# A change to a kernel

A Trainium2 kernel in raw Bass. Each change is traced through the code before it is run; then its result is given, and at the end why.

## The inputs

The reference program's inputs, by name, type and shape:

~~~text
x: float32 [8192, 128]
adj: int32 [8192, 8192]
L1_gnn_W: float32 [128, 128]
L1_gnn_a: float32 [256, 1]
L2_gnn_W: float32 [128, 128]
L2_gnn_a: float32 [256, 1]
L3_gnn_W: float32 [128, 128]
L3_gnn_a: float32 [256]
~~~

## The kernel

This version passes the check below. Parts that the changes do not touch are left out, as marked.

~~~python
from contextlib import ExitStack
import concourse.bass as bass
from concourse import mybir
F32 = mybir.dt.float32
BF16 = mybir.dt.bfloat16
FP8 = mybir.dt.float8e4
I32 = mybir.dt.int32
U32 = mybir.dt.uint32
U8 = mybir.dt.uint8
ALU = mybir.AluOpType
ACT = mybir.ActivationFunctionType
AXX = mybir.AxisListType.X
P = 128
N = 8192
F = 128
T = N // P
HALF = N // 2
WORD = 16
WPG = P // WORD
COLS = WPG + 1
HG = T // 2
NW = N // WORD
# ... lines 23 to 31 left out
CI = 512
NC = N // CI
TC = CI // P
TRB = 8
HT = HALF // P // TRB
# ... lines 37 to 40 left out
QJ = T // 4
# ... lines 42 to 44 left out
WR = 4
AR = 4
EXPO_AT = 46
def hold(eng, sem, value):
    eng.wait_ge(sem, value)
    if not isinstance(value, int):
        eng.sem_inc(SPARE[0], 1)
# ... lines 52 to 67 left out
    def __init__(self, eng, sem, base=0):
        self.eng, self.sem, self.base, self.n = eng, sem, base, 0
# ... lines 70 to 78 left out
    def __init__(self, eng, sem, start=0):
        self.eng, self.sem, self.n = eng, sem, 0
        self.reg = eng.alloc_register(f"tally_{sem.name}")
        eng.reg_mov(self.reg, start)
    def wait(self, n=1):
        self.eng.reg_add(self.reg, self.reg, n)
        hold(self.eng, self.sem, self.reg)
    def did(self, ins):
        self.n += 1
        ins.then_inc(self.sem, 1)
    def settle(self):
        n, self.n = self.n, 0
        self.wait(n)
    def do(self, ins):
        self.did(ins)
        self.settle()
def neighbour_max(nc, x, adj, mask_t, x_ext, nm, deg, consts):
    ident_b, powers, code_no = consts
    with ExitStack() as ctx:
        sb = lambda n, s, d: ctx.enter_context(nc.sbuf_tensor(n, s, d))
# ... lines 99 to 105 stand in the diff
        high = sb("high", [P, NW], F32)
        keys = sb("keys", [P, NW + (DEEP - 1) * MORE], F32)
        many = sb("many", [P, MORE], F32)
        many_no = sb("many_no", [P, MORE], I32)
        many_high = sb("many_high", [P, MORE], F32)
        srt = sb("srt", [P, SRT], F32)
        bit = sb("bit", [P, SRT], I32)
        base = sb("base", [P, SRT], I32)
        pad = sb("pad", [P, SRT], F32)
        junk = sb("junk", [P, T], F32)
        idx = sb("idx", [P, 2, SRT], U32)
        part = sb("part", [P, GROUPS + T // 8, F], F32)
        need = sb("need", [P, 2, 4], BF16)
        need_i = sb("need_i", [1, 2, 4], I32)
        pen = sb("pen", [P, 2, T], BF16)
        pen_t = sb("pen_t", [T, 2, P], BF16)
        counts = sb("counts", [P, T], F32)
# ... lines 123 to 125 left out
        missed = sb("missed", [P, 1], F32)
        missed_all = sb("missed_all", [P, 1], F32)
        flag = sb("flag", [P, 1], I32)
        ones = sb("ones", [P, 1], BF16)
        tp = [ctx.enter_context(nc.psum_tensor(f"tp{i}", [P, TRB, P], BF16)) for i in range(2)]
        tally_ps = ctx.enter_context(nc.psum_tensor("tally_ps", [P, 2, CI], F32))
        tally = tally_ps[:, :, 0:HG * COLS].rearrange("p b (g c) -> p b g c", c=COLS)
        cnt, code_ps = tally[:, :, :, WPG], tally[:, :, :, 0:WPG]
        pen_ps = tp[0][0:T, 0, :]
        need_ps = tp[0][0:1, 1, 0:8].bitcast(F32)
        sums = [ctx.enter_context(nc.psum_tensor(f"sums{i}", [P, 8, F], F32)) for i in range(2)]
        x_in = sem("x_in")
        x_copied = sem("x_copied")
        split = sem("split")
        low_ready = sem("low_ready")
        low_in = sem("low_in")
        adj_in = [sem("adj_in0"), sem("adj_in1")]
# ... lines 143 to 149 stand in the diff
        need_made = sem("need_made")
        need_in = sem("need_in")
        pen_turned = sem("pen_turned")
        pen_in = sem("pen_in")
        sums_ready = sem("sums_ready")
        sums_used = sem("sums_used")
        dve_step = sem("dve_step")
        idx_ready = sem("idx_ready")
        gathered = [sem(f"gathered{g}") for g in range(SURE)]
        blanked = sem("blanked")
        rest_ready = sem("rest_ready")
        ring_used = sem("ring_used")
        missed_ready = sem("missed_ready")
        missed_shared = sem("missed_shared")
        flag_ready = sem("flag_ready")
        fb_adj = sem("fb_adj")
        fb_adj_used = sem("fb_adj_used")
        fb_x = sem("fb_x")
        fb_step = sem("fb_step")
# ... lines 169 to 177 stand in the diff
            for h in range(2):
                sp.dma_start(adjb[:, h, :], adj[0:P, h * HALF:(h + 1) * HALF]).then_inc(adj_in[h], 16)
            with sp.Fori(1, T) as t:
                for h in range(2):
                    hold(sp, mask_ready, t * 2 - 1 + h)
                    sp.dma_start(adjb[:, h, :], adj[bass.ds(t * P, P), h * HALF:(h + 1) * HALF]).then_inc(adj_in[h], 16)
            sp.wait_ge(flag_ready, 1)
            more = sp.value_load(flag[0:1, 0:1], min_val=0, max_val=1)
            with sp.If(more != 0):
                with sp.Fori(0, T) as t:
                    hold(sp, fb_adj_used, t + 1)
                    sp.dma_start(adjb[:, :, :].rearrange("p h n -> p (h n)"), adj[bass.ds(t * P, P), :]).then_inc(fb_adj, 16)
                    with sp.Fori(0, N // FJ) as s:
                        hold(sp, fb_step, (t * (N // FJ) + s) * 3 + 1)
                        sp.dma_start(
                            xb, x[bass.ds(s * FJ, FJ), :].rearrange("j f -> (j f)").partition_broadcast(P),
                        ).then_inc(fb_x, 16)
        @block.gpsimd
        def _(pool):
            pool.dma_start(x_ext[0:N, :], x).then_inc(x_copied, 16)
            pool.wait_ge(low_ready, 1)
            pool.dma_start(x_ext[N:N + 1, :], part[0:1, 0, :]).then_inc(low_in, 16)
# ... lines 200 to 203 left out
            pool.sem_inc(blanked, 1)
            def gather(k, g, done):
                for s in range(FIRST[g], FIRST[g] + SIZES[g]):
                    pool.indirect_dma_start(ring[:, s, :], None, x_ext,
                                            bass.IndirectOffsetOnAxis(ap=idx[:, k, s:s + 1], axis=0)).then_inc(done, 16)
            def rest_in():
                extra.wait(0)
                blanks.wait(0)
                pool.sem_inc(rest_ready, 1)
# ... lines 213 to 220 left out
                for g in range(SURE, GROUPS):
                    hold(pool, ring_used, t * GROUPS + g + 1)
                    rows = pool.value_load(need_i[0:1, k, g - SURE:g - SURE + 1], min_val=0, max_val=P)
                    with pool.If(rows != 0):
                        gather(k, g, low_in)
                        pool.reg_add(extra.reg, extra.reg, 16 * SIZES[g])
                    with pool.If(rows == 0):
                        nc.gpsimd.memset(ring[:, FIRST[g]:FIRST[g] + SIZES[g], :], -BIG).then_inc(blanked, 1)
                        pool.reg_add(blanks.reg, blanks.reg, 1)
            tile(0, 0, True)
            with pool.Fori(0, T // 2 - 1) as it:
                tile(it * 2 + 1, 1)
                tile(it * 2 + 2, 0)
            tile(T - 1, 1)
            rest_in()
            pool.wait_ge(missed_ready, 1)
            nc.gpsimd.partition_all_reduce(missed_all[:, :], missed[:, :], P, bass.bass_isa.ReduceOp.max).then_inc(missed_shared, 1)
# ... lines 238 to 271 stand in the diff
            pe.wait_ge(split, 5)
            def sum_groups(t, k):
                hold(pe, pen_ready, t + 1)
                hold(pe, need_made, t + 1)
                nc.tensor.matmul(need_ps, ones[:, :], need[:, k % 2, :], start=True, stop=True)
                nc.tensor.transpose(pen_ps, pen[:, k % 2, :], ident_b[:, :]).then_inc(pen_turned, 1)
                pe.wait_ge(pen_in, t + 1)
                for e in range(T // 8):
                    pe.wait_ge(sums_used, t * (T // 8) + e + 1)
                    for half in range(2):
                        g0 = 8 * e + 4 * half
                        nc.tensor.matmul(sums[e % 2][:, 4 * half:4 * half + 4, :].rearrange("p g f -> p (g f)"), pen_t[:, k % 2, :],
# ... lines 284 to 295 stand in the diff
                            pe.wait_ge(evacuated, t * 8 + h * HT + b + 1)
                            for i in range(TRB):
                                j = (b * TRB + i) * P
                                last = nc.tensor.transpose(tp[(h * HT + b) % 2][:, i, :], maskb[:, h, j:j + P], ident_b[:, :])
                            last.then_inc(transposed, 1)
# ... lines 301 to 314 stand in the diff
            dve.sem_inc(sums_used, 2)
            dve.sem_inc(cnt_used, 1)
            steps = Tally(dve, dve_step)
            nc.vector.memset(part[0:1, 0, :], -BIG).then_inc(low_ready, 1)
            steps.do(nc.vector.memset(ones[:, :], 1.0))
            steps.do(nc.vector.memset(need[:, :, :], 0.0))
            dve.wait_ge(x_in, 16)
            for k in range(3):
                nc.vector.tensor_copy(xs[:, k, :, :], nm[:, :, :]).then_inc(split, 1)
                dve.wait_ge(split, 2 * k + 1)
                if k < 2:
                    nc.vector.tensor_tensor(out=nm[:, :, :], in0=nm[:, :, :], in1=xs[:, k, :, :], op=ALU.subtract).then_inc(split, 1)
                    dve.wait_ge(split, 2 * k + 2)
            dve.wait_ge(low_in, 16)
            def single(t, e):
                hold(dve, sums_ready, t * (T // 8) + e + 1)
                nc.vector.tensor_reduce(part[:, GROUPS + e, :], sums[e % 2][:, :, :].rearrange("p g f -> p f g"), axis=AXX,
                                        op=ALU.max).then_inc(sums_used, 1)
            def extract(t, k, first=False):
# ... lines 334 to 344 left out
                nc.vector.tensor_scalar(pen[:, k % 2, :], c, 1.0, -BIG, ALU.not_equal, ALU.mult).then_inc(pen_ready, 1)
                did(nc.vector.tensor_reduce(deg[:, bass.ds(t, 1)], c, axis=AXX, op=ALU.add))
                do(nc.vector.tensor_scalar(several[:, :], c, 2.0, None, ALU.is_ge))
                did(nc.vector.tensor_tensor(out=x.rearrange("p (b g w) -> p b g w", b=2, w=WPG), in0=code_ps,
                                            in1=several[:, :].rearrange("p (b g) -> p b g", b=2).unsqueeze(3).to_broadcast([P, 2, HG, WPG]), op=ALU.mult))
                do(nc.vector.tensor_tensor(out=junk[:, :], in0=several[:, :], in1=c, op=ALU.mult), 0)
                dve.sem_inc(cnt_used, 1)
                did(nc.vector.tensor_reduce(due[:, bass.ds(t, 1)], junk[:, :], axis=AXX, op=ALU.add))
# ... lines 353 to 370 left out
                did(nc.vector.tensor_reduce(found[:, bass.ds(t, 1)], pad[:, 0:SLOTS], axis=AXX, op=ALU.add))
                nc.vector.tensor_copy(need[:, k % 2, 0:GROUPS - SURE], pad[:, FIRST[SURE]:SLOTS:SIZES[-1]]).then_inc(need_made, 1)
                do(nc.vector.tensor_tensor(out=base[:, :], in0=base[:, :], in1=bit[:, :], op=ALU.add))
                do(nc.vector.scalar_tensor_tensor(out=pad[:, :], in0=base[:, :], scalar=-127.0 - N, in1=pad[:, :], op0=ALU.add, op1=ALU.mult))
                do(nc.vector.tensor_scalar(idx[:, k % 2, :], pad[:, :], float(N), None, ALU.add))
                dve.sem_inc(idx_ready, 1)
            def finish(t):
# ... lines 378 to 383 left out
                                            op=ALU.max).then_inc(ring_used, 1)
                hold(dve, ring_used, (t + 2) * GROUPS)
                hold(dve, sums_used, (t + 1) * (T // 8) + 2)
                steps.do(nc.vector.tensor_reduce(nm[:, bass.ds(t, 1), :].rearrange("p o f -> p (o f)"), part[:, :, :].rearrange("p g f -> p f g"),
                                                 axis=AXX, op=ALU.max))
            extract(0, 0, True)
            with dve.Fori(0, T // 2 - 1) as it:
                for k in range(2):
                    extract(it * 2 + k + 1, k + 1)
                    finish(it * 2 + k)
            extract(T - 1, T - 1)
            finish(T - 2)
            for e in range(T // 8):
                single(T - 1, e)
            finish(T - 1)
            steps.do(nc.vector.tensor_tensor(out=due[:, :], in0=due[:, :], in1=found[:, :], op=ALU.not_equal))
            nc.vector.tensor_reduce(missed[:, :], due[:, :], axis=AXX, op=ALU.max).then_inc(missed_ready, 1)
# ... lines 401 to 407 stand in the diff
                dve.sem_inc(fb_step, 1)
                chunks = N // FJ
                with dve.Fori(0, T) as t:
                    hold(dve, fb_adj, (t + 1) * 16)
                    nc.vector.tensor_scalar(lim, adjb[:, :, :].rearrange("p h n -> p (h n)"), 0.0, 2.0, ALU.not_equal, ALU.mult).then_inc(nm_done, 1)
                    hold(dve, nm_done, t * 3 + 1)
                    nc.vector.tensor_scalar(lim, lim, -1.0, BIG, ALU.add, ALU.mult).then_inc(nm_done, 1)
                    nc.vector.memset(part[:, 0, :], -BIG).then_inc(nm_done, 1)
                    hold(dve, nm_done, t * 3 + 3)
                    with dve.Fori(0, chunks) as s:
                        n = (t * chunks + s) * 3 + 1
                        hold(dve, fb_x, (t * chunks + s + 1) * 16)
                        nc.vector.tensor_tensor(
                            out=tmp.rearrange("p (j f) -> p j f", f=F), in0=xb.rearrange("p (j f) -> p j f", f=F),
                            in1=lim[:, bass.ds(s * FJ, FJ)].unsqueeze(2).to_broadcast([P, FJ, F]), op=ALU.min).then_inc(fb_step, 1)
                        hold(dve, fb_step, n + 1)
                        nc.vector.tensor_reduce(part[:, 1, :], tmp.rearrange("p (j f) -> p f j", f=F), axis=AXX, op=ALU.max).then_inc(fb_step, 1)
# ... lines 425 to 427 left out
                    nc.vector.tensor_copy(nm[:, bass.ds(t, 1), :].rearrange("p o f -> p (o f)"), part[:, 0, :]).then_inc(fb_adj_used, 1)
                    hold(dve, fb_adj_used, t + 2)
def first_norm(nc, x, X, deg, has, stats):
    with ExitStack() as ctx:
        sem = SEMS[0]
        bn = ctx.enter_context(nc.sbuf_tensor("bn0", [P, T, 6], F32))
# ... lines 434 to 437 left out
        def _(sp):
            sp.dma_start(xin[:, :, :], x.rearrange("(t p) f -> p t f", p=P)).then_inc(x_in, 16)
        @block.vector
        def _(dve):
            s = Steps(dve, step)
            s.do(nc.vector.tensor_scalar(has[:, :], deg[:, :], 1.0, None, ALU.min))
            s.do(nc.vector.tensor_tensor(out=X[:, :, :], in0=X[:, :, :], in1=has[:, :].unsqueeze(2).to_broadcast([P, T, F]), op=ALU.mult))
# ... lines 445 to 452 left out
def normalise(nc, dve, act_sqrt, sqrt_done, s, X, stats, rstd):
    s.do(nc.vector.tensor_scalar(rstd[:, :], stats[:, :, 1], EPS, None, ALU.add))
    dve.sem_inc(act_sqrt, 1)
# ... lines 456 to 458 left out
    s.do(nc.vector.tensor_tensor(out=X[:, :, :], in0=X[:, :, :], in1=rstd[:, :].unsqueeze(2).to_broadcast([P, T, F]), op=ALU.mult))
def attention_layer(nc, layer, W, a_src, a_dst, mask_t, X, has, stats, rstd, ident, lastrow, nhd, dest):
    cut = layer == 1
    with ExitStack() as ctx:
        sb = lambda n, s, d: ctx.enter_context(nc.sbuf_tensor(f"{n}_{layer}", s, d))
        names = [0]
        def sem(n):
            names[0] += 1
            return SEMS[0](f"{n}_{layer}")
        XT = sb("XT", [P, N], F32)
        GX = sb("GX", [P, T, F], F32)
# ... lines 470 to 479 left out
        E = sb("E", [P, T], F32)
# ... lines 481 to 484 left out
        bn = sb("bn", [P, TC, 6], F32)
        mv = sb("mv", [P, TC, 2], F32)
        banks = [ctx.enter_context(nc.psum_tensor(f"bank{i}_{layer}", [P, 512], F32)) for i in range(8)]
        with ExitStack() as pctx:
# ... lines 489 to 501 left out
            def _(sp):
                sp.dma_start(Wn[:, :], W).then_inc(w_in, 16)
                sp.dma_start(A3[:, 0:1], a_src).then_inc(w_in, 16)
                sp.dma_start(A3[:, 1:2], a_dst).then_inc(w_in, 16)
            @block.gpsimd
            def _(pool):
                pool.wait_ge(dm_sb, 1)
                nc.gpsimd.partition_all_reduce(D[:, :], dm[:, :], P, bass.bass_isa.ReduceOp.max).then_inc(d_all, 1)
            @block.tensor
            def _(pe):
                pe.wait_ge(w_in, 48)
                nc.tensor.transpose(banks[4][:, 0:P], Wn[:, :], ident[:, :]).then_inc(wt_ps, 1)
                pe.wait_ge(wt_sb, 2)
                nc.tensor.matmul(banks[5][:, 0:3], WT[:, :], A3[:, :], start=True, stop=True).then_inc(u_ps, 1)
                if not cut:
                    pe.wait_ge(cm_sb, 1)
                    nc.tensor.matmul(banks[7][:, 0:F], cm[:, :], Wn[:, :], start=True, stop=True).then_inc(wa_ps, 1)
                pe.wait_ge(x_ready, 1)
                for g in range(NG):
                    if g >= 4:
                        pe.wait_ge(ev, g - 3)
                    for k in range(4):
                        last = nc.tensor.transpose(banks[g % 4][:, k * P:(k + 1) * P], X[:, 4 * g + k, :], ident[:, :])
                    last.then_inc(tr, 1)
                pe.wait_ge(u_sb, 2)
                pe.wait_ge(ev, NG)
                for t in range(T):
                    last = nc.tensor.matmul(banks[6][:, 3 * t:3 * t + 3], XT[:, t * P:(t + 1) * P], U3[:, :], start=True, stop=True)
                last.then_inc(sd_ps, 1)
                if not cut:
                    pe.wait_ge(mean_sb, 1)
                    nc.tensor.matmul(banks[4][0:1, 0:F], zc[:, :], Wn[:, :], start=True, stop=True).then_inc(mean_ps, 1)
            @block.scalar
            def _(act):
                act.wait_ge(act_sqrt, 1)
                nc.scalar.activation(rstd[:, :], rstd[:, :], ACT.Sqrt).then_inc(sqrt_done, 1)
                for g in range(NG):
                    act.wait_ge(tr, g + 1)
                    nc.scalar.activation(XT[:, g * CI:(g + 1) * CI], banks[g % 4][:, :], ACT.Copy).then_inc(ev, 1)
                act.wait_ge(nb_sb, 1)
                nc.scalar.activation(E[:, :], sdh[:, :, 1], ACT.Exp, bias=nb[:, 0:1], scale=0.8).then_inc(egb, 1)
# ... lines 543 to 546 left out
            def _(dve):
                s = Steps(dve, step)
                if not cut:
                    s.do(nc.vector.tensor_tensor(out=cm[:, :], in0=ident[:, :], in1=lastrow[:, :], op=ALU.subtract))
                    dve.sem_inc(cm_sb, 1)
                normalise(nc, dve, act_sqrt, sqrt_done, s, X, stats, rstd)
                dve.sem_inc(x_ready, 1)
                nc.vector.memset(A3[:, 2:3], 1.0).then_inc(wt_sb, 1)
                dve.wait_ge(wt_ps, 1)
                nc.vector.tensor_copy(WT[:, :], banks[4][:, 0:P]).then_inc(wt_sb, 1)
                dve.wait_ge(u_ps, 1)
                nc.vector.tensor_copy(U3[:, :], banks[5][:, 0:3]).then_inc(u_sb, 1)
                dve.wait_ge(u_sb, 1)
                nc.vector.tensor_copy(Urep[:, :], U3[:, 0:1].to_broadcast([P, P])).then_inc(u_sb, 1)
                if not cut:
                    dve.wait_ge(wa_ps, 1)
                    s.do(nc.vector.tensor_copy(Wa[:, 0:F], banks[7][:, 0:F]))
                    s.do(nc.vector.tensor_copy(Wa[:, F:F + 1], lastrow[:, 0:1]))
                dve.wait_ge(sd_ps, 1)
                s.do(nc.vector.tensor_copy(sdh[:, :, :].rearrange("p t c -> p (t c)"), banks[6][:, 0:3 * T]))
                nc.vector.tensor_reduce(dm[:, :], sdh[:, :, 1], axis=AXX, op=ALU.max).then_inc(dm_sb, 1)
                dve.wait_ge(d_all, 1)
                for k, r in enumerate((-0.8, -0.2, -1.0)):
                    s.did(nc.vector.tensor_scalar(nb[:, k:k + 1], D[:, :], r, None, ALU.mult))
                s.settle()
                dve.sem_inc(nb_sb, 1)
                if not cut:
                    s.do(nc.vector.tensor_reduce(zc[:, :], XT[:, :], axis=AXX, op=ALU.add))
                    s.do(nc.vector.tensor_scalar(zc[:, :], zc[:, :], 1.0 / N, None, ALU.mult))
                    dve.sem_inc(mean_sb, 1)
                dve.wait_ge(egb, 3 if cut else 2)
                if cut:
                    v = sdh[:, :, 2]
                    s.do(nc.vector.tensor_scalar(v, v, 0.0, None, ALU.not_equal))
                    s.did(nc.vector.tensor_tensor(out=G[:, :], in0=G[:, :], in1=v, op=ALU.mult))
                    s.did(nc.vector.tensor_tensor(out=B[:, :], in0=B[:, :], in1=v, op=ALU.mult))
                    s.settle()
                s.did(nc.vector.tensor_tensor(out=GX[:, :, :], in0=X[:, :, :], in1=G[:, :].unsqueeze(2).to_broadcast([P, T, F]), op=ALU.mult))
                if cut:
                    s.do(nc.vector.memset(dest["tiny"][:, :], TINY))
                    s.do(nc.vector.memset(dest["kg"][:, :, :], 0.0))
                    s.do(nc.vector.memset(dest["km"][:, :, :], 0.0))
                    for src, at, out in ((B, 0, "km"), (G, 3, "km")):
                        s.do(nc.vector.tensor_scalar(rest[:, :], src[:, :], 0.5, None, ALU.mult))
                        for k in range(3):
                            part = dest[out][:, :, at + k]
                            s.do(nc.vector.tensor_copy(part, rest[:, :]))
                            s.do(nc.vector.tensor_tensor(out=rest[:, :], in0=rest[:, :], in1=part, op=ALU.subtract))
                    s.do(nc.vector.tensor_copy(dest["kg"][:, :, 0:3], dest["km"][:, :, 0:3]))
                    s.do(nc.vector.tensor_scalar(dest["kg"][:, :, 3:6], dest["km"][:, :, 3:6], -1.0, None, ALU.mult))
                    s.do(nc.vector.tensor_copy(dest["km"][:, :, 6], v))
                else:
                    s.settle()
                    s.do(nc.vector.tensor_copy(GX[:, :, F - 1], G[:, :]))
                    dve.wait_ge(mean_ps, 1)
# ... lines 602 to 608 stand in the diff
        hp = sb("hp", [P, TC, F], F32)
        ex = num[:, :].rearrange("p (k f) -> p k f", f=F) if cut else sb("ex", [P, TC, F], F32)[:, :, :]
        rd = sb("rd", [P, TC], F32)
        z = sb("z", [P, 1 if cut else 2, CI], F32)
        nhc = None if cut else sb("nhc", [1, 2, CI], F32)
        z_ps, z_made, nh_in = sem("z_ps"), sem("z_made"), [sem("nh_in0"), sem("nh_in1")]
        if cut:
            signs = sb("signs", [P, AR, CI], BF16)
            u = sb("u", [P, 4, CI], BF16)
            den7 = sb("den7", [8, CI], F32)
            den = sb("den", [P, CI], F32)
            tiny = dest["tiny"]
            ratio = sb("ratio", [P, 2, CI], F32)
            theta = sb("theta", [P, 2, CI], F32)
        mask_in = [[sem(f"mask_in{b}{k}") for k in range(4)] for b in range(2)]
        q_ready, q_used, w_made, w_used = sem("q_ready"), sem("q_used"), sem("w_made"), sem("w_used")
        num_ready, num_used, acc_done = sem("num_ready"), sem("num_used"), sem("acc_done")
        post_ps, post_step, post_used, ex_done, mn_done = sem("post_ps"), sem("post_step"), sem("post_used"), sem("ex_done"), sem("mn_done")
        if cut:
            sign_made, low_done, den_made, g_made, g_used, u_made, den_ps, den_sb, rep_ps, chain, ln_done, th_done, rep_used = (
                sem(n) for n in ("sign_made", "low_done", "den_made", "g_made", "g_used", "u_made", "den_ps", "den_sb", "rep_ps", "chain", "ln_done", "th_done", "rep_used"))
# ... lines 630 to 635 stand in the diff
            chunk(0, 0, True)
            with eng.Fori(0, NC // 2 - 1) as it:
                chunk(it * 2 + 1, 1, False)
                chunk(it * 2 + 2, 0, False)
            if say_last:
                chunk(NC - 1, 1, False, True)
            else:
                chunk(NC - 1, 1, False)
            end(NC - 1, 1)
# ... lines 645 to 652 stand in the diff
            with sp.Fori(0, NC // 2 - 1) as it:
                for b in range(2):
                    for k in range(4):
                        hold(sp, w_made, (it * 2 + b) * T + (k + 1) * QJ)
                        load(it * 2 + b + 2, b, k)
        if cut:
            @block.gpsimd
            def _(pool):
                signs_in, chain_steps = Tally(pool, sign_made), Tally(pool, chain)
                def chunk(c, b):
                    for j in range(T):
# ... lines 664 to 670 stand in the diff
                    hold(pool, low_done, c + 1)
                    s.do(nc.gpsimd.tensor_tensor(out=theta[:, b, :], in0=theta[:, b, :], in1=z[:, 0, :], op=ALU.subtract))
                with pool.Fori(0, NC // 2) as it:
                    chunk(it * 2, 0)
                    chunk(it * 2 + 1, 1)
        else:
            @block.gpsimd
            def _(pool):
                def load(c, b):
                    pool.dma_start(nhc[0:1, b, :], nhd[:, bass.ds(c * CI, CI)]).then_inc(nh_in[b], 16)
                for b in range(2):
                    load(b, b)
                with pool.Fori(0, NC // 2 - 1) as it:
                    for b in range(2):
                        hold(pool, post_ps, it * 2 + b + 1)
                        load(it * 2 + b + 2, b)
        @block.tensor
        def _(pe):
            def row_terms(c):
                if cut:
                    pe.wait_ge(rep_used, c + 1)
                nc.tensor.matmul(banks[7][:, :], Urep[:, :], XT[:, bass.ds(c * CI, CI)], start=True, stop=True).then_inc(z_ps, 1)
            def post(c, b):
                if not cut:
                    pe.wait_ge(nh_in[b], (c - b + 2) * 8)
                pe.wait_ge(num_ready, c + 1)
                pe.wait_ge(post_used, c + 1)
                for k in range(TC):
                    out = hb[k // 2]
                    o = (k % 2) * PO
                    lhs = num[:, k * P:(k + 1) * P]
                    if cut:
                        last = nc.tensor.matmul(out[:, o:o + F], lhs, Wn[:, :], start=True, stop=True)
                    else:
                        nc.tensor.matmul(out[:, o:o + F + 1], lhs, Wa[:, :], start=True, stop=False)
                        last = nc.tensor.matmul(out[:, o:o + F + 1], nhc[0:1, b, k * P:(k + 1) * P], mrow[0:1, :], start=False, stop=True)
                last.then_inc(post_ps, 1)
# ... lines 708 to 714 stand in the diff
                for k in range(3):
                    last = nc.tensor.matmul(banks[5 + k][:, :], dest["sel"][0:8, k, :], den7[:, :], start=True, stop=True)
                last.then_inc(rep_ps, 1)
            def chunk(c, b, first, last_chunk=False):
                if first:
                    row_terms(0)
                    if cut:
                        for j in range(T):
                            denominator(0, 0, j)
                        spread(0)
                if cut and not last_chunk:
                    row_terms(c + 1)
                ahead = 0
                for j in range(T):
                    if j == (24 if cut else 8) and not first:
                        post(c - 1, 1 - b)
                    if j == 32 and not last_chunk and not cut:
# ... lines 732 to 739 left out
                    last = nc.tensor.matmul(acc[b][:, :], GX[:, j, :], w[:, j % WR, :], start=(j == 0), stop=(j == T - 1))
                    last.then_inc(w_used, 1)
            w_in_order = Tally(pe, w_made)
            g_in_order = Tally(pe, g_made) if cut else None
            chunks(pe, chunk, post, True)
        @block.scalar
        def _(act):
            def take(c, b):
                hold(act, w_used, WR + (c + 1) * T)
# ... lines 749 to 754 left out
            def chunk(c, b, first):
                hold(act, q_used, c + 1)
                hold(act, z_ps, c + 1)
                nc.scalar.activation(z[:, b, :], banks[7][:, :], ACT.Relu, bias=D[:, 0:1]).then_inc(z_made, 1)
# ... lines 759 to 763 left out
            def row_values(c, b):
                hold(act, q_used, c + 1)
                hold(act, z_ps, c + 1)
                nc.scalar.activation(z[:, 0, :], banks[7][:, :], ACT.Relu, bias=D[:, 0:1]).then_inc(z_made, 1)
                hold(act, z_made, c + 1)
                nc.scalar.activation(qb[:, b, :], z[:, 0, :], ACT.Exp, scale=-0.8).then_inc(q_ready, 1)
            def signs_and_limits(c, b, expo_of=None):
                for j in range(T):
# ... lines 772 to 774 left out
                    nc.scalar.activation(signs[:, j % AR, :], qb[:, b, :], ACT.Sign, bias=E[:, j:j + 1], scale=-1.0).then_inc(sign_made, 1)
                hold(act, g_used, AR + (c + 1) * T)
                nc.scalar.activation(den7[:, :], banks[4][0:8, :], ACT.Copy).then_inc(den_sb, 1)
                hold(act, den_made, c + 1)
                nc.scalar.activation(theta[:, b, :], den[:, :], ACT.Ln, scale=THR, bias=tiny[:, 0:1]).then_inc(ln_done, 1)
# ... lines 780 to 782 left out
                nc.scalar.activation(theta[:, b, :], theta[:, b, :], ACT.Exp, scale=0.8).then_inc(th_done, 1)
# ... lines 784 to 791 left out
            signs_free = Tally(act, g_used) if cut else None
            if cut:
                act.sem_inc(g_used, AR)
# ... lines 795 to 797 left out
            if cut:
                cut_chunk(0, 0, True)
                with act.Fori(0, NC // 2 - 1) as it:
                    cut_chunk(it * 2 + 1, 1, False)
                    cut_chunk(it * 2 + 2, 0, False)
                expo(NC - 2)
                expo(NC - 1)
# ... lines 805 to 807 left out
        def _(dve):
            dve.sem_inc(post_used, 1)
            dve.sem_inc(num_used, 1)
            dve.sem_inc(w_used, WR)
            if cut:
                dve.sem_inc(rep_used, 1)
            dve.sem_inc(q_used, 2)
# ... lines 815 to 818 left out
            def scale_sums(c, b):
                hold(dve, w_used, WR + (c + 1) * T)
                s = post_steps
                s.do(nc.vector.tensor_tensor(out=num[:, :], in0=acc[b][:, :], in1=ratio[:, b, :], op=ALU.mult))
                s.did(nc.vector.tensor_tensor(out=num[:, :], in0=num[:, :], in1=XT[:, bass.ds(c * CI, CI)], op=ALU.add))
                s.settle()
                dve.sem_inc(num_ready, 1)
            def ratios(c, b, ln=True):
# ... lines 827 to 829 left out
                post_steps.do(nc.vector.tensor_tensor(out=den[:, :], in0=banks[6][:, :], in1=qb[:, b, :], op=ALU.mult))
                post_steps.do(nc.vector.tensor_tensor(out=den[:, :], in0=den[:, :], in1=banks[5][:, :], op=ALU.add))
                dve.sem_inc(den_made, 1)
                post_steps.do(nc.vector.tensor_scalar(ratio[:, b, :], den[:, :], TINY, None, ALU.max))
                post_steps.do(nc.vector.reciprocal(ratio[:, b, :], ratio[:, b, :]))
                post_steps.do(nc.vector.tensor_tensor(out=ratio[:, b, :], in0=banks[7][:, :], in1=ratio[:, b, :], op=ALU.mult))
                dve.sem_inc(rep_used, 1)
            def post(c, b):
                hold(dve, post_ps, c + 1)
                dve.sem_inc(num_used, 1)
                s = post_steps
                raw = [hb[k // 2][:, (k % 2) * PO:(k % 2) * PO + F + 1] for k in range(TC)]
# ... lines 842 to 845 left out
                else:
# ... lines 847 to 849 left out
                    for k in range(2):
                        s.did(nc.vector.tensor_tensor(out=hp[:, 2 * k:2 * k + 2, :], in0=hb[k][:, :].rearrange("p (a n) -> p a n", a=2)[:, :, 0:F],
                                                      in1=rd[:, 2 * k:2 * k + 2].unsqueeze(2).to_broadcast([P, 2, F]), op=ALU.mult))
                    s.settle()
                dve.sem_inc(post_used, 1)
                nc.vector.tensor_scalar(ex, hp[:, :, :], 0.0, None, ALU.min).then_inc(mn_done, 1)
            def post_rest(c, b):
                s = post_steps
                hold(dve, ex_done, c + 1)
                s.do(nc.vector.scalar_tensor_tensor(out=hp[:, :, :], in0=hp[:, :, :], scalar=0.0, in1=ex, op0=ALU.max, op1=ALU.add))
                xc = X[:, bass.ds(c * TC, TC), :]
                s.do(nc.vector.scalar_tensor_tensor(out=xc, in0=hp[:, :, :], scalar=-1.0, in1=xc, op0=ALU.add, op1=ALU.add))
                for k in range(TC):
                    last = nc.vector.bn_stats(bn[:, k, :], X[:, bass.ds(c * TC + k, 1), :].rearrange("p o f -> p (o f)"))
                s.do(last)
                for k in range(TC):
                    last = nc.vector.bn_aggr(mv[:, k, :], bn[:, k, :])
                s.do(last)
                s.do(nc.vector.tensor_copy(stats[:, bass.ds(c * TC, TC), :], mv[:, :, :]))
            def chunk(c, b, first, last_chunk=False):
                q = qb[:, b, :]
                hold(dve, q_ready, c + 1)
                if cut:
                    if first:
                        ratios(0, 0, False)
                    hold(dve, th_done, c + 1)
# ... lines 876 to 882 stand in the diff
                        if j + 1 < T:
                            keep(j + 1)
                        u_done.wait()
                        w_free.wait()
                        nc.vector.scalar_tensor_tensor(out=w[:, j % WR, :], in0=q, scalar=E[:, j:j + 1], in1=u[:, j % 4, :],
                                                       op0=ALU.max, op1=ALU.mult).then_inc(w_made, 1)
                        if j == 16 and not first:
                            scale_sums(c - 1, 1 - b)
                        if j == 28 and not first:
                            post(c - 1, 1 - b)
                        if j == 42 and not first:
                            post_rest(c - 1, 1 - b)
                        if j == RATIOS_AT and not last_chunk:
                            ratios(c + 1, 1 - b)
                else:
                    for j in range(T):
# ... lines 899 to 905 stand in the diff
                        if j == 28 and not first:
                            post_rest(c - 1, 1 - b)
                hold(dve, w_made, (c + 1) * T)
                dve.sem_inc(q_used, 1)
            def wait_of(c, b):
                return (c - b + 2) * 8
            def end(c, b):
                if cut:
                    scale_sums(c, b)
                post(c, b)
# ... lines 916 to 922 stand in the diff
        SPARE[:] = [ctx.enter_context(nc.semaphore("spare"))]
        sb = lambda n, s, d: ctx.enter_context(nc.sbuf_tensor(n, s, d))
        X = sb("X", [P, T, F], F32)
        ident = sb("ident", [P, P], F32)
        lastrow = sb("lastrow", [P, P], F32)
        deg = sb("deg", [P, T], F32)
        has = sb("has", [P, T], F32)
        stats = sb("stats", [P, T, 2], F32)
        rstd = sb("rstd", [P, T], F32)
        sel = sb("sel", [8, 3, P], F32)
        with Phase(nc), ExitStack() as c0:
            sb0 = lambda n, s, d: c0.enter_context(nc.sbuf_tensor(n, s, d))
            ident_b = sb0("ident_b", [P, P], BF16)
            powers = sb0("powers", [P, COLS], BF16)
            code_no = sb0("code_no", [P, NW], I32)
            with ExitStack() as c1:
                power_i = c1.enter_context(nc.sbuf_tensor("power_i", [P, WPG], I32))
# ... lines 940 to 960 left out
                def _(dve):
# ... lines 962 to 965 left out
                    nc.vector.tensor_copy(powers[:, 0:WPG], power_i[:, :].bitcast(F32)).then_inc(again, 1)
                    nc.vector.memset(powers[:, WPG:COLS], 1.0).then_inc(again, 1)
                    dve.wait_ge(again, 2)
            neighbour_max(nc, x, adj, mask_t, x_ext, X, deg, (ident_b, powers, code_no))
            first_norm(nc, x, X, deg, has, stats)
        with Phase(nc), ExitStack() as c2:
# ... lines 972 to 977 left out
            def _(dve):
                nc.vector.tensor_scalar(nohas[:, :], has[:, :], -1.0, 1.0, ALU.mult, ALU.add).then_inc(a, 1)
# ... lines 980 to 986 left out
            def _(sp):
                sp.wait_ge(c, 1)
                sp.dma_start(nhd.rearrange("o (t p) -> (o t) p", p=P), nhT[:, :]).then_inc(d, 16)
                sp.wait_ge(d, 16)
        kg = sb("kg", [P, T, 8], BF16)
        km = sb("km", [P, T, 8], BF16)
        tiny = sb("tiny", [P, 1], F32)
        dest = {"kg": kg, "km": km, "sel": sel, "tiny": tiny}
        with Phase(nc):
            attention_layer(nc, 1, W1, a1[0:F, :], a1[F:2 * F, :], mask_t, X, has, stats, rstd, ident, lastrow, nhd, dest)
        with Phase(nc):
            attention_layer(nc, 2, W2, a2[0:F, :], a2[F:2 * F, :], mask_t, X, has, stats, rstd, ident, lastrow, nhd, dest)
        with Phase(nc):
            attention_layer(nc, 3, W3, a3[F:2 * F, :], a3[0:F, :], mask_t, X, has, stats, rstd, ident, lastrow, nhd, dest)
        with Phase(nc), ExitStack() as c3:
# ... lines 1002 to 1004 left out
            def _(dve):
                normalise(nc, dve, want, got, Steps(dve, step), X, stats, rstd)
                dve.sem_inc(ready, 1)
# ... lines 1008 to 1012 left out
            def _(sp):
                sp.wait_ge(ready, 1)
                sp.dma_start(out.rearrange("(t p) f -> p t f", p=P), X[:, :, :]).then_inc(done, 16)
                sp.wait_ge(done, 16)
_INS = ["x", "adj", "L1_gnn_W", "L1_gnn_a", "L2_gnn_W", "L2_gnn_a", "L3_gnn_W", "L3_gnn_a"]
def kernel(**inputs):
# ... lines 1019 to 1023 left out
    for name in _INS:
# ... lines 1025 to 1028 left out
        args.append(nc.dram_tensor(f"in_{name}", a.shape, mybir.dt.from_np(a.dtype), kind="ExternalInput").ap())
    out = nc.dram_tensor("out", (N, F), F32, kind="ExternalOutput").ap()
# ... lines 1031 to 1033 left out
~~~

## The check

Each version is built for the chip and then run in the instruction-level simulator with its race detector on. The run must end, and the outputs must be finite and agree with the reference within bounds. A version can fail by a data race, a semaphore race, a deadlock, NaN or inf, wrong values, a read of memory that it has not written, or a refusal by the build. The simulator fills memory that was never written with NaN and refuses most reads of bytes that still belong to an earlier tile.

## Change 1, to the kernel above

~~~diff
--- before.py
+++ after.py
@@ -99,7 +99,7 @@
         sem = SEMS[0]
         adjb = sb("adjb", [P, 2, HALF], I32)
         maskb = sb("maskb", [P, 2, HALF], BF16)
-        stage = sb("stage", [P, T, CI], FP8)
+        stage = sb("stage", [P, 2, T, P], FP8)
         ring = sb("ring", [P, SLOTS, F], F32)
         xs = sb("xs", [P, 3, T, F], BF16)
         codes = sb("codes", [P, NW], F32)
@@ -143,7 +143,7 @@
         mask_ready = sem("mask_ready")
         transposed = sem("transposed")
         evacuated = sem("evacuated")
-        stage_out = sem("stage_out")
+        stage_out = [sem("stage_out0"), sem("stage_out1")]
         counted = sem("counted")
         cnt_used = sem("cnt_used")
         pen_ready = sem("pen_ready")
@@ -169,9 +169,9 @@
         nm_done = sem("nm_done")
         block = ctx.enter_context(nc.Block())
         lim = xs[:, :, :, :].rearrange("p k t f -> p (k t f)").bitcast(F32)[:, 0:N]
-        FJ = 64
-        xb = stage[:, :, :].rearrange("p a b -> p (a b)").bitcast(F32)
-        tmp = adjb[:, :, :].rearrange("p h n -> p (h n)").bitcast(F32)
+        FJ = 32
+        xb = stage[:, :, :, :].rearrange("p k a b -> p (k a b)").bitcast(F32)
+        tmp = adjb[:, 0, :].bitcast(F32)
         @block.sync
         def _(sp):
             sp.dma_start(nm[:, :, :], x.rearrange("(t p) f -> p t f", p=P)).then_inc(x_in, 16)
@@ -238,34 +238,35 @@
         @block.scalar
         def _(act):
             act.sem_inc(evacuated, 2)
-            act.sem_inc(stage_out, 16)
+            for k in range(2):
+                act.sem_inc(stage_out[k], 16)
             def turn_in(t, k):
                 hold(act, pen_turned, t + 1)
                 nc.scalar.activation(need_i[0:1, k % 2, :], need_ps, ACT.Copy).then_inc(need_in, 1)
                 nc.scalar.activation(pen_t[:, k % 2, :], pen_ps, ACT.Copy).then_inc(pen_in, 1)
             def stages(it, first):
-                for k in range(TC):
-                    t = it * TC + k
+                for k in range(2):
+                    t = it * 2 + k
                     for h in range(2):
                         hold(act, adj_in[h], (t + 1) * 16)
                         hold(act, transposed, t * 8 + (h + 1) * HT)
                         nc.scalar.activation(maskb[:, h, :], adjb[:, h, :], ACT.Sign).then_inc(mask_ready, 1)
-                    if k == 0:
-                        hold(act, stage_out, (it + 1) * 16)
+                    hold(act, stage_out[k], (it + 1) * 16)
                     for b in range(2 * HT):
                         hold(act, transposed, t * 8 + 8 + b + 1)
-                        nc.scalar.activation(stage[:, b * TRB:(b + 1) * TRB, k * P:(k + 1) * P],
+                        nc.scalar.activation(stage[:, k, b * TRB:(b + 1) * TRB, :],
                                              tp[b % 2][:, :, :], ACT.Copy, saturate=False).then_inc(evacuated, 1)
                     if k or not first:
-                        turn_in(t - 1, k - 1)
-                hold(act, evacuated, 2 + (it + 1) * 8 * TC)
-                act.dma_start(mask_t[bass.ds(it, 1), :, :].rearrange("c p n -> p (c n)"),
-                              stage[:, :, :].rearrange("p a b -> p (a b)").bitcast(U8)).then_inc(stage_out, 16)
+                        turn_in(t - 1, 1 - k)
+                    hold(act, evacuated, 2 + (t + 1) * 8)
+                    act.dma_start(mask_t[bass.ds(t, 1), :, :].rearrange("c p n -> p (c n)"),
+                                  stage[:, k, :, :].rearrange("p a b -> p (a b)").bitcast(U8)).then_inc(stage_out[k], 16)
             stages(0, True)
-            with act.Fori(1, T // TC) as it:
+            with act.Fori(1, T // 2) as it:
                 stages(it, False)
             turn_in(T - 1, T - 1)
-            act.wait_ge(stage_out, (NC + 1) * 16)
+            for k in range(2):
+                act.wait_ge(stage_out[k], (T // 2 + 1) * 16)
         @block.tensor
         def _(pe):
             pe.sem_inc(transposed, 8)
@@ -284,12 +285,12 @@
                                          ident_b[0:T, g0:g0 + 4].unsqueeze(2).to_broadcast([T, 4, F]), start=True, stop=False, skip_group_check=True)
                         for g in range(4):
                             for part_ in range(3):
-                                last = nc.tensor.matmul(sums[e % 2][:, 4 * half + g, :], stage[:, g0 + g, k * P:(k + 1) * P], xs[:, part_, g0 + g, :],
+                                last = nc.tensor.matmul(sums[e % 2][:, 4 * half + g, :], stage[:, k, g0 + g, :], xs[:, part_, g0 + g, :],
                                                         start=False, stop=(part_ == 2), skip_group_check=True)
                     last.then_inc(sums_ready, 1)
             def tiles(it, first):
-                for k in range(TC):
-                    t = it * TC + k
+                for k in range(2):
+                    t = it * 2 + k
                     for h in range(2):
                         pe.wait_ge(mask_ready, t * 2 + h + 1)
                         for b in range(HT):
@@ -301,14 +302,14 @@
                     hold(pe, evacuated, t * 8 + 8 + 2)
                     hold(pe, cnt_used, t + 1)
                     for g in range(T):
-                        last = nc.tensor.matmul(tally[:, g // HG, g % HG, :], stage[:, g, k * P:(k + 1) * P], powers[:, :], start=True, stop=True)
+                        last = nc.tensor.matmul(tally[:, g // HG, g % HG, :], stage[:, k, g, :], powers[:, :], start=True, stop=True)
                     last.then_inc(counted, 1)
                     if k or not first:
-                        sum_groups(t - 1, (k - 1) % TC)
+                        sum_groups(t - 1, 1 - k)
             tiles(0, True)
-            with pe.Fori(1, T // TC) as it:
+            with pe.Fori(1, T // 2) as it:
                 tiles(it, False)
-            sum_groups(T - 1, TC - 1)
+            sum_groups(T - 1, 1)
         @block.vector
         def _(dve):
             dve.sem_inc(ring_used, GROUPS)
@@ -401,7 +402,8 @@
             dve.wait_ge(missed_shared, 1)
             nc.vector.tensor_copy(flag[:, :], missed_all[:, :]).then_inc(flag_ready, 1)
             dve.wait_ge(flag_ready, 1)
-            dve.wait_ge(stage_out, (NC + 1) * 16)
+            for k in range(2):
+                dve.wait_ge(stage_out[k], (T // 2 + 1) * 16)
             more = dve.value_load(flag[0:1, 0:1], min_val=0, max_val=1)
             with dve.If(more != 0):
                 dve.sem_inc(fb_adj_used, 1)
@@ -602,7 +604,7 @@
                     s.did(nc.vector.tensor_copy(mrow[0:1, 0:F], banks[4][0:1, 0:F]))
                     s.did(nc.vector.memset(mrow[0:1, F:F + 1], 1.0))
                 s.settle()
-        m = sb("m", [P, 2, T, CI], FP8)
+        m = sb("m", [P, 2, TC, T, P], FP8)
         w = sb("w", [P, WR, CI], F32)
         qb = sb("q", [P, 2, CI], F32)
         num = sb("num", [P, CI], F32)
@@ -630,6 +632,8 @@
         block = ctx.enter_context(nc.Block())
         acc = banks[0:2]
         hb = banks[2:4]
+        def by_tile(ap):
+            return ap.rearrange("p (k n) -> p k n", n=P)
         PO = CI // 2
         made = [0]
         def chunks(eng, chunk, end, say_last=False):
@@ -645,8 +649,8 @@
         @block.sync
         def _(sp):
             def load(c, b, k):
-                src = mask_t[bass.ds(c, 1), :, :].rearrange("c p (t n) -> p (c t) n", n=CI)
-                sp.dma_start(m[:, b, k * QJ:(k + 1) * QJ, :].bitcast(U8), src[:, k * QJ:(k + 1) * QJ, :]).then_inc(mask_in[b][k], 16)
+                src = mask_t[bass.ds(c * TC, TC), :, k * QJ * P:(k + 1) * QJ * P].rearrange("c p n -> p c n")
+                sp.dma_start(m[:, b, :, k * QJ:(k + 1) * QJ, :].rearrange("p c t n -> p c (t n)").bitcast(U8), src).then_inc(mask_in[b][k], 16)
             for b in range(2):
                 for k in range(4):
                     load(b, b, k)
@@ -664,7 +668,7 @@
                         if j % QJ == 0:
                             hold(pool, mask_in[b][j // QJ], (c - b + 2) * 8)
                         signs_in.wait()
-                        nc.gpsimd.tensor_tensor(out=signs[:, j % AR, :], in0=signs[:, j % AR, :], in1=m[:, b, j, :], op=ALU.mult).then_inc(g_made, 1)
+                        nc.gpsimd.tensor_tensor(out=by_tile(signs[:, j % AR, :]), in0=by_tile(signs[:, j % AR, :]), in1=m[:, b, :, j, :], op=ALU.mult).then_inc(g_made, 1)
                     s = chain_steps
                     hold(pool, ln_done, c + 1)
                     s.do(nc.gpsimd.tensor_tensor(out=z[:, 0, :], in0=z[:, 0, :], in1=theta[:, b, :], op=ALU.add))
@@ -708,7 +712,7 @@
             def denominator(c, b, j):
                 g_in_order.wait()
                 nc.tensor.matmul(banks[4][0:8, :], dest["kg"][:, j, :], signs[:, j % AR, :], start=(j == 0), stop=False)
-                nc.tensor.matmul(banks[4][0:8, :], dest["km"][:, j, :], m[:, b, j, :], start=False, stop=(j == T - 1)).then_inc(g_used, 1)
+                nc.tensor.matmul(by_tile(banks[4][0:8, :]), dest["km"][:, j, :], m[:, b, :, j, :], start=False, stop=(j == T - 1)).then_inc(g_used, 1)
             def spread(c):
                 pe.wait_ge(den_sb, c + 1)
                 pe.wait_ge(z_made, c + 1)
@@ -876,7 +880,7 @@
                     def keep(j):
                         if j % QJ == 0:
                             hold(dve, mask_in[b][j // QJ], wait_of(c, b))
-                        nc.vector.scalar_tensor_tensor(out=u[:, j % 4, :], in0=theta[:, b, :], scalar=E[:, j:j + 1], in1=m[:, b, j, :],
+                        nc.vector.scalar_tensor_tensor(out=by_tile(u[:, j % 4, :]), in0=by_tile(theta[:, b, :]), scalar=E[:, j:j + 1], in1=m[:, b, :, j, :],
                                                        op0=ALU.is_le, op1=ALU.mult).then_inc(u_made, 1)
                     keep(0)
                     for j in range(T):
@@ -899,7 +903,7 @@
                         if j % QJ == 0:
                             hold(dve, mask_in[b][j // QJ], wait_of(c, b))
                         w_free.wait()
-                        nc.vector.scalar_tensor_tensor(out=w[:, j % WR, :], in0=q, scalar=E[:, j:j + 1], in1=m[:, b, j, :],
+                        nc.vector.scalar_tensor_tensor(out=by_tile(w[:, j % WR, :]), in0=by_tile(q), scalar=E[:, j:j + 1], in1=m[:, b, :, j, :],
                                                        op0=ALU.max, op1=ALU.mult).then_inc(w_made, 1)
                         if j == 24 and not first:
                             post(c - 1, 1 - b)
@@ -916,7 +920,7 @@
                 post_rest(c, b)
             chunks(dve, chunk, end, True)
 def program(nc, x, adj, W1, a1, W2, a2, W3, a3, out):
-    mask_t = nc.dram_tensor("mask_t", [NC, P, T * CI], U8, kind="Internal").ap()
+    mask_t = nc.dram_tensor("mask_t", [T, P, N], U8, kind="Internal").ap()
     x_ext = nc.dram_tensor("x_ext", [N + 1, F], F32, kind="Internal").ap()
     nhd = nc.dram_tensor("nhd", [1, N], F32, kind="Internal").ap()
     with ExitStack() as ctx:
~~~

### Trace

1. The diff, hunk by hunk.
- `stage` goes from [P, T, CI] to [P, 2, T, P] FP8, and `stage_out` becomes two semaphores.
- The fallback gets `FJ` = 32, a new `xb` view of `stage`, and `tmp` on `adjb[:, 0, :]` only.
- Scalar: priming, `stages` over two tiles per trip, one store per tile, final waits.
- Tensor: `sum_groups` and the tally read `stage[:, k, g, :]`; `tiles` runs two tiles per trip.
- Vector: waits on both `stage_out` semaphores before the fallback.
- Layers: `m` becomes [P, 2, TC, T, P]; `by_tile` is added; the load, the Pool product, the denominator matmul, `keep` and the w product are reshaped.
- `mask_t` becomes [T, P, N].

2. Sizes. `stage` was 64 * 512 = 32768 bytes per partition and is now 2 * 64 * 128 = 16384, so it shrinks. `m` stays at 2 * 4 * 64 * 128 = 65536. `mask_t` holds 64 * 128 * 8192 bytes, as did 16 * 128 * 32768. No space question arises.

3. Trip counts. T // 2 = 32: a peeled trip 0, then `Fori(1, 32)`, covers t = 0..63. Each trip has k = 0, 1 and t = it * 2 + k, so k is the parity of t. `sum_groups(t - 1, 1 - k)` therefore uses the parity of t - 1; `turn_in(t - 1, 1 - k)` does too. The vector side writes `pen[:, k % 2, :]` with `extract(it * 2 + k + 1, k + 1)`, again the parity of the tile. The tails are `sum_groups(T - 1, 1)` and `turn_in(T - 1, T - 1)`, where 63 % 2 = 1. Slots agree.

4. Can Scalar overwrite a `stage` slot that TensorE still reads? Tile t goes to slot k, which last held tile t - 2. Its readers are the tally of t - 2 and `sum_groups(t - 2)`, which the PE program places inside tile t - 1 after that tile's tally. Scalar writes batch b of tile t after `hold(act, transposed, t * 8 + 8 + b + 1)`. `transposed` starts at 8 and gains 8 per tile, so for t = 2, b = 0 the value 25 means the first transpose batch of tile 2 is complete (8 + 16 + 1). That batch follows `sum_groups(0)` in the PE stream, and the Trainium skill's TensorE page states that matmuls start and complete in program order. For t = 63 the value is 513 = 8 + 504 + 1, behind `sum_groups(61)`. Two slots are enough for PE.

5. Can Scalar overwrite a slot that the store still reads? `stage_out[k]` is primed to 16 and each store adds 16. Trip `it` waits for (it + 1) * 16: trip 0 meets the prime, trip 1 needs 32, the store of trip 0; trip 31 needs 512 = 16 + 31 stores. At each wait no later store on that semaphore is in flight, because the next store of that slot is issued behind the wait. Separate semaphores per slot avoid the mixing of partial increments from two DMAs. With one semaphore and two stores open, that mixing would have been real. The final waits ask (32 + 1) * 16 = 528 = 16 + 32 * 16, and both Scalar and Vector have them.

6. Does the store read finished bytes? `hold(act, evacuated, 2 + (t + 1) * 8)`: primed by 2, eight copies per tile; t = 0 gives 10 and t = 63 gives 514, all copies so far. PE's tally wait `t * 8 + 8 + 2` is the same number. So both readers are behind completion of the copies.

7. Does placing the store after `turn_in` create a cycle? `turn_in(t - 1)` needs `pen_turned` t, which PE gives in tile t after the tally. That tally needs only the evacuations, already issued. PE then waits `pen_in` t, given by that `turn_in`. Nothing on PE or Vector waits for a store before Vector's two `stage_out` waits ahead of the fallback, so a later store blocks nobody. The `stage_out[k]` wait depends only on a store issued earlier. No cycle.

8. Do `need_ps` and `pen_ps` in `tp[0]` suffer? PE writes them only in `sum_groups`, after `hold(pe, evacuated, t * 8 + 8 + 2)`, and waits `pen_in` before going on to the next tile's transposes. This order is unchanged by two-tile trips.

9. Fallback. `xb` is 16384 bytes = 4096 floats = 32 * 128. `tmp` is `adjb[:, 0, :]`, 4096 words. The product writes `p (j f)` with j = 32: 4096. `lim` has N floats, sliced by `bass.ds(s * FJ, FJ)` for s to 255: up to 8192. SP and Vector both use N // FJ, so `fb_step` targets stay in step. Does `tmp` destroy adjacency still needed? `lim` is completed (`nm_done`, t * 3 + 1) before the products, and the next row load waits `fb_adj_used`. Is `xb` filled over an open store? SP's fill waits for `fb_step` 1, which Vector gives after both `stage_out` waits. The largest `fb_x` target doubles to 262144; the Trainium skill does not state a semaphore ceiling, and the old 131072 was already past 16 bits. This stays as a small doubt.

10. Layout in DRAM. The store puts `stage[:, k, :, :]`, 8192 bytes per partition, at mask_t[t, p, :], with byte g * 128 + i for source group g and target column i of tile t. A load takes `mask_t[bass.ds(c * TC, TC), :, k * 2048:(k + 1) * 2048]` as [128, 4, 2048]. The destination `m[:, b, :, k * QJ:(k + 1) * QJ, :]` folds (t n) to 16 * 128 = 2048 contiguous bytes, giving [128, 4, 2048] with step 8192. Shapes match; partitions are dim 0, as the DMA rules demand. Last chunk: c = 15 gives tiles 60..63, in bounds. Element (c', j, i) is target c * 512 + c' * 128 + i, which is column n = c' * 128 + i of `by_tile`. The values are those of the old layout.

11. Are loads into `m` ordered with readers? Quarter k covers j in 16k..16k+15 for all four c'. Loads into different quarters interleave in address but share no byte. Readers at j wait `mask_in[b][j // QJ]` for (c - b + 2) * 8: c = 0 gives 16, c = 15 gives 128 = 8 loads. Reloads wait `w_made` for (it * 2 + b) * T + (k + 1) * QJ, behind the last vector read of that quarter. In the cut layer the Pool and PE reads come before `th_done` through the denominator chain, hence before `w_made` of that chunk. A detector that compared only bounding ranges would object; nothing printed supports that.

12. Operand rules. `by_tile(banks[4][0:8, :])` is [8, 4, 128], still the one 2 KiB bank, 512 columns. The moving operand `m[:, b, :, j, :]` is [128, 4, 128] with step 8192, inside a 16-bit step. The other matmul of the pair writes the same elements flat with `start=(j == 0)`, so the accumulation bits cover the same columns. `keep`, the w product and the Pool product have all operands as [128, 4, 128]; all SBUF tensors start at partition 0, so no quadrant mismatch arises, and Pool touches no PSUM. In `stage[:, k, g, :]` the stationary operand is 128 contiguous columns.

13. Weighing. Slots, counts and views agree at first, middle and last trips. The riskiest new access is Scalar's copy into `stage[:, k, ...]` with two slots in place of four; it is closed by `hold(act, transposed, t * 8 + 8 + b + 1)` against PE and `hold(act, stage_out[k], (it + 1) * 16)` against the store. Remaining doubts are the treatment of the interleaved quarter loads and the larger fallback counts. The forecast is a pass.

Verdict before the run: it passes the check (chance of passing: 88 in 100).

### Result

The version passed the check. It also gave the right result on a Trainium2 chip.

## Why change 1 passed

A near version failed with a semaphore race:

~~~text
SemaphoreRace: Activation (I-1085) waits for semaphore $114 stage_out >= 48, which can be met by Activation (I-1028) (incremented it to 48) and also by Activation (I-1056) (incremented it to 64): on hardware the wait may pass after either.
~~~

From that version to this one:

~~~diff
--- before.py
+++ after.py
@@ -144,5 +144,5 @@
         transposed = sem("transposed")
         evacuated = sem("evacuated")
-        stage_out = sem("stage_out")
+        stage_out = [sem("stage_out0"), sem("stage_out1")]
         counted = sem("counted")
         cnt_used = sem("cnt_used")
@@ -239,5 +239,6 @@
         def _(act):
             act.sem_inc(evacuated, 2)
-            act.sem_inc(stage_out, 32)
+            for k in range(2):
+                act.sem_inc(stage_out[k], 16)
             def turn_in(t, k):
                 hold(act, pen_turned, t + 1)
@@ -251,5 +252,5 @@
                         hold(act, transposed, t * 8 + (h + 1) * HT)
                         nc.scalar.activation(maskb[:, h, :], adjb[:, h, :], ACT.Sign).then_inc(mask_ready, 1)
-                    hold(act, stage_out, (t + 1) * 16)
+                    hold(act, stage_out[k], (it + 1) * 16)
                     for b in range(2 * HT):
                         hold(act, transposed, t * 8 + 8 + b + 1)
@@ -260,10 +261,11 @@
                     hold(act, evacuated, 2 + (t + 1) * 8)
                     act.dma_start(mask_t[bass.ds(t, 1), :, :].rearrange("c p n -> p (c n)"),
-                                  stage[:, k, :, :].rearrange("p a b -> p (a b)").bitcast(U8)).then_inc(stage_out, 16)
+                                  stage[:, k, :, :].rearrange("p a b -> p (a b)").bitcast(U8)).then_inc(stage_out[k], 16)
             stages(0, True)
             with act.Fori(1, T // 2) as it:
                 stages(it, False)
             turn_in(T - 1, T - 1)
-            act.wait_ge(stage_out, (T + 2) * 16)
+            for k in range(2):
+                act.wait_ge(stage_out[k], (T // 2 + 1) * 16)
         @block.tensor
         def _(pe):
@@ -401,5 +403,6 @@
             nc.vector.tensor_copy(flag[:, :], missed_all[:, :]).then_inc(flag_ready, 1)
             dve.wait_ge(flag_ready, 1)
-            dve.wait_ge(stage_out, (T + 2) * 16)
+            for k in range(2):
+                dve.wait_ge(stage_out[k], (T // 2 + 1) * 16)
             more = dve.value_load(flag[0:1, 0:1], min_val=0, max_val=1)
             with dve.If(more != 0):
~~~

The riskiest place is the reuse of a `stage` slot while its store is in flight. A store is now issued per tile, and the store of tile t - 1 may still be open when tile t's copies start. The rule comes from the message and from the Trainium skill's page "DMA: Bandwidth & Descriptors": up to 16 engines finish independently, so two DMAs in flight on one semaphore can fill a count together before the first has landed.

The near version primed `stage_out` with 32 and waited `(t + 1) * 16`. At t = 2 that is 48, the level after tile 0's store; tile 1's store takes it to 64. Nothing ordered those stores across the DMA engines, so the message names both as able to meet the wait, and slot 0 could be overwritten while tile 0's store still read it.

Here `hold(act, stage_out[k], (it + 1) * 16)` counts only stores of slot k, primed with 16. The next store of that slot is issued behind this wait, so only the earlier one can raise it: trip 1 needs 32, trip 31 needs 512. PE's reads of the slot are closed by `hold(act, transposed, t * 8 + 8 + b + 1)`, 25 at tile 2, behind `sum_groups` of tile 0. The chip result shows the passing version only; no chip run of the near version is shown.

The trace in hindsight. The forecast was right. Step 5 decided it and named the fault the near version shows. Step 7 is false where the tally "needs only the evacuations": it also stands behind `hold(pe, cnt_used, t + 1)`, and `pen_turned` also needs `pen_ready` and `need_made`; those come from Vector, which waits for no store there, so the conclusion holds. Step 9 is false in "`lim` is completed (`nm_done`, t * 3 + 1)": that count marks the first pass, which ends the read of `adjb`; `lim` is complete at t * 3 + 2, and the products wait for t * 3 + 3. Step 11 is false for PE where it says that readers at j wait on `mask_in`: the denominator matmul waits only through `g_in_order` on `g_made`, which Pool gives behind its own `mask_in` wait, so the order holds. Step 11's order for Pool and PE reads in the cut layer rests partly on left-out lines. The pass settles its doubt about interleaved quarter loads; whether the run took the fallback, and so the 262144 target, is not shown.

To carry over. When a store is split so that two can be open at once, check for every wait on their semaphore that each increment it does not count is ordered after the wait or after the increments it counts; one semaphore per buffer slot does this when the next store of the slot is issued behind the wait.
